# A change to a kernel

A Trainium2 kernel in Tile for eight cores. Each change is traced through the code before it is run; then its result is given, and at the end why.

## The reference

~~~python
import numpy as np
import jax
import jax.numpy as jnp
def _softmax(x, axis=-1):
    return jax.nn.softmax(x, axis=axis)
def _gelu(x):
    return jax.nn.gelu(x, approximate=True)
def _silu(x):
    return jax.nn.silu(x)
def _sigmoid(x):
    return jax.nn.sigmoid(x)
def _layernorm(x, axis=-1, eps=1e-5):
    m = jnp.mean(x, axis=axis, keepdims=True)
    v = jnp.var(x, axis=axis, keepdims=True)
    return (x - m) / jnp.sqrt(v + eps)
def _scatter_add(tgt, idx, src, axis=0):
    return tgt.at[idx].add(src)
def _segment_sum(src, seg, n):
    return jax.ops.segment_sum(src, seg, n)
kernel_name = 'mk_rec_standalone_d1_rec_572006'
def setup_float32(seed: int = 0):
    np.random.seed(seed)
    _w = jnp.asarray
    def _rec_inputs():
        import jax
        import jax.numpy as jnp
        _rk = jax.random.key(0)
        r_x = -0.000520686 + 1.00062 * jax.random.normal(jax.random.fold_in(_rk, 1), (1024, 512), jnp.float32)
        return r_x
    r_x = _rec_inputs()
    def _L0_rec_setup():
        import jax, jax.numpy as jnp
        import numpy as np
        FEATURE_SIZE = 512
        MODEL_SIZE = 512
        EMBEDDING_SIZE = 64
        BATCH = 4096
        key = jax.random.key(0)
        k_x, k_w, k_lw, k_lb = jax.random.split(key, 4)
        x = jax.random.normal(k_x, (BATCH, FEATURE_SIZE), dtype=jnp.float32)
        weight = jax.random.uniform(k_w, (EMBEDDING_SIZE, FEATURE_SIZE, MODEL_SIZE), dtype=jnp.float32)
        bound = 1.0 / np.sqrt(FEATURE_SIZE)
        lin_w = jax.random.uniform(k_lw, (MODEL_SIZE, FEATURE_SIZE), dtype=jnp.float32, minval=-bound, maxval=bound)
        lin_b = jax.random.uniform(k_lb, (MODEL_SIZE,), dtype=jnp.float32, minval=-bound, maxval=bound)
        return {'x': x, 'weight': weight, 'lin_w': lin_w, 'lin_b': lin_b}
    _L0_rec_all = _L0_rec_setup()
    _L0_rec_in = {k: v for k, v in _L0_rec_all.items() if k in ('weight', 'lin_w', 'lin_b', )}
    del _L0_rec_all
    return {
        "r_x": r_x,
        "L0_rec_weight": _L0_rec_in["weight"],
        "L0_rec_lin_w": _L0_rec_in["lin_w"],
        "L0_rec_lin_b": _L0_rec_in["lin_b"],
    }
def reference_float32(r_x, L0_rec_weight, L0_rec_lin_w, L0_rec_lin_b):
    import jax
    import jax.numpy as jnp
    def _L0_rec_ref(x, weight, lin_w, lin_b):
        import jax, jax.numpy as jnp
        import numpy as np
        FEATURE_SIZE = 512
        MODEL_SIZE = 512
        EMBEDDING_SIZE = 64
        BATCH = 4096
        out_lin = x @ lin_w.T + lin_b
        xv = jnp.einsum('bf,efm->bem', x, weight)
        zp = jnp.einsum('bf,efm->bem', jnp.square(x), jnp.square(weight))
        interaction = 0.5 * jnp.sum(jnp.square(xv) - zp, axis=1)
        return out_lin + interaction
    y = _L0_rec_ref(r_x, L0_rec_weight, L0_rec_lin_w, L0_rec_lin_b)
    return y
def setup_inputs():
    return {k: jnp.asarray(v).astype(jnp.bfloat16) for k, v in setup_float32(0).items()}
def reference(**inputs):
    out = reference_float32(**{k: v.astype(jnp.float32) for k, v in inputs.items()})
    return jax.tree.map(lambda v: v.astype(jnp.bfloat16), out)
~~~

## The kernel

This version passes the check below.

~~~python
from concourse import mybir
from concourse.masks import make_identity
BF = mybir.dt.bfloat16
F32 = mybir.dt.float32
ALU = mybir.AluOpType
ACTF = mybir.ActivationFunctionType
ENG = mybir.EngineType
M = 64
E = 64
NB = 8
EC = 8
NC = E // EC
WP = ((4, 5), (6, 7))
POOL_W = (1, 2, 3, 4)
POOL_SQ = (1, 2, 3)
ACT_W = (0, 4, 5, 6, 7)
DVE_W = (0, 5, 6, 7)
def input_shard_spec():
    ax = ("core_a", "core_b", "hbm")
    return {
        "L0_rec_weight": (None, None, ax),
        "L0_rec_lin_w": (ax, None),
        "L0_rec_lin_b": (ax,),
    }
def kernel(tc, ins, outs):
    nc = tc.nc
    x, w, lw, lb = (ins[k] for k in ("r_x", "L0_rec_weight", "L0_rec_lin_w", "L0_rec_lin_b"))
    out = outs[0]
    with (
        tc.sbuf_pool(name="const", bufs=1) as cp,
        tc.sbuf_pool(name="work", bufs=4) as wp,
        tc.sbuf_pool(name="squares", bufs=16) as sp,
        tc.sbuf_pool(name="mid", bufs=8) as mp,
        tc.sbuf_pool(name="w2", bufs=2) as qp,
        tc.sbuf_pool(name="held", bufs=4) as hp,
        tc.psum_pool(name="ps", bufs=7) as pp,
        tc.psum_pool(name="ps1", bufs=1) as pp1,
    ):
        ident = cp.tile([128, 128], BF, name="ident")
        half = cp.tile([128, 128], BF, name="half")
        zt = cp.tile([128, 256], BF, name="zt")
        xb = [cp.tile([128, 512], BF, name=f"xb{t}") for t in range(NB)]
        wt = [cp.tile([128, EC, 4, M], BF, name=f"wt{k}") for k in range(NC)]
        tw = [[cp.tile([128, EC, 2, M], BF, name=f"tw{g}_{i}") for i in range(4)] for g in range(len(WP))]
        lwn = cp.tile([M, 512], BF, name="lwn")
        bias = cp.tile([128, M], BF, name="bias")
        xT = [cp.tile([128, 4, 128], BF, name=f"xT{t}") for t in range(NB)]
        x2T = [cp.tile([128, 4, 128], BF, name=f"x2T{t}") for t in range(NB)]
        sx = [[cp.tile([128, 2, 128], BF, name=f"sx{i}_{j}") for j in range(4)] for i in range(NB // 2)]
        lwT = cp.tile([128, 4, M], BF, name="lwT")
        s2 = cp.tile([128, 4, M], BF, name="s2")
        wacc = cp.tile([128, 4 * M], F32, name="wacc")
        waccp = cp.tile([128, 4 * M], F32, name="waccp")
        sq0 = [cp.tile([128, EC, M], BF, name=f"sq0_{t}") for t in range(NB)]
        qd = [cp.tile([128, EC, M], BF, name=f"qd{i}") for i in range(3)]
        accb = cp.tile([128, 4, M], BF, name="accb")
        r2 = cp.tile([128, NB, M], F32, name="r2")
        res = cp.tile([128, NB, M], BF, name="res")
        every = cp.tile([128, NB, 8, M], BF, name="every")
        lz = pp1.tile([128, NB, M], F32, name="lz")
        tiny = cp.tile([128, 1], F32, name="tiny")
        V = nc.vector
        xv = x.rearrange("(t p) f -> t p f", p=128)
        def load_w(k, a, b):
            nc.sync.dma_start(
                out=wt[k][:, a:b].rearrange("p e c m -> p e (c m)"),
                in_=w[k * EC + a:k * EC + b].rearrange("e (p c) m -> p e (c m)", c=4),
            )
        def load_x(t):
            nc.sync.dma_start(out=xb[t][:], in_=xv[t])
        V.memset(zt[:], 0.0)
        with tc.manual_schedule(engines={ENG.SP}):
            load_x(0)
            load_w(0, 0, 2)
            load_w(0, 2, 4)
            load_x(1)
            load_w(0, 4, 8)
            for t in range(2, NB):
                load_x(t)
            for k in range(1, NC):
                load_w(k, 0, EC)
        make_identity(nc, ident[:])
        nc.gpsimd.tensor_scalar_mul(half[:], ident[:], 0.5)
        clk = {"pe": 11800.0, "dve": 11800.0, "act": 11800.0}
        chains = []
        later = []
        room = [450.0]
        LAT = 200.0
        DEP = 127.0
        def push(ops, ready=None, gate=None, prio=5):
            chains.append([clk["pe"] if ready is None else ready, list(ops), gate, prio])
        def dve_now(cost, ready, fn):
            run_dve(ready)
            fn()
            clk["dve"] = max(clk["dve"], ready) + cost
            return clk["dve"]
        def act_now(cost, ready, fn):
            run_act(ready)
            fn()
            clk["act"] = max(clk["act"], ready) + cost
            return clk["act"]
        def run_dve(until):
            while chains:
                ok = [ch for ch in chains if ch[2] is None or ch[2]()]
                if not ok:
                    return
                hit = [ch for ch in ok if ch[0] <= clk["dve"]]
                ch = min(hit, key=lambda c: c[3]) if hit else min(ok, key=lambda c: c[0])
                start = max(clk["dve"], ch[0])
                if start >= until:
                    return
                cost, fn = ch[1].pop(0)
                fn()
                clk["dve"] = start + cost
                ch[0] = clk["dve"] + DEP
                if not ch[1]:
                    chains.remove(ch)
        def run_act(until):
            while True:
                it = min(later, key=lambda c: c[0]) if later else None
                start = max(clk["act"], it[0]) if it else until
                if start < until:
                    later.remove(it)
                    clk["act"] = start + it[1]
                    it[2](clk["act"])
                elif not (until - clk["act"] > room[0] and until < 1e8 and act_extra()):
                    return
        def tick(dt):
            clk["pe"] += dt
            run_act(clk["pe"])
            run_dve(clk["pe"])
        def drain():
            while later or chains:
                n = len(later) + sum(len(c[1]) for c in chains)
                run_act(1e9)
                run_dve(1e9)
                assert n > len(later) + sum(len(c[1]) for c in chains)
        def transpose_x(t):
            ps = pp.tile([128, 512], F32, name="mm")
            pt = ps[:].bitcast(BF)[:, 0:512].rearrange("p (c b) -> p c b", c=4)
            for c in range(4):
                nc.tensor.transpose(pt[:, c], xb[t][:].rearrange("b (p c) -> b c p", c=4)[:, c, :], ident[:])
            if t == 0:
                V.tensor_copy(xT[t][:, 0:2], pt[:, 0:2])
                nc.scalar.copy(xT[t][:, 2:4], pt[:, 2:4])
            else:
                V.tensor_copy(xT[t][:], pt)
        pend = {t: [] for t in range(NB)}
        seen = set()
        def mms(t, k, dst, a=0, b=EC):
            for c in range(4):
                nc.tensor.matmul(dst, xT[t][:, c, :], wt[k][:, a:b, c, :], start=c == 0, stop=c == 3)
        done = [0] * NB
        quad = {}
        run = []
        ran = []
        def quad_ap(t):
            return qd[t % 3][:]
        def add_square(t, ap, ready):
            p = pend[t]
            p.append(ap)
            if t == NB - 2 and t in seen:
                prev = run[-1] if run else quad_ap(t)
                def more(prev=prev):
                    V.tensor_add(nxt[:], prev, ap)
                nxt = mp.tile([128, EC, M], BF, name="s")
                run.append(nxt[:])
                n = len(run)
                push(
                    [(335, lambda: (more(), ran.append(n)))], ready + LAT,
                    lambda: done[t] == 1 and len(ran) == n - 1, 1,
                )
                return
            if len(p) < 4:
                return
            s = [None, None, None]
            def pair(i):
                def f():
                    s[i] = mp.tile([128, EC, M], BF, name="s")
                    V.tensor_add(s[i][:], p[2 * i], p[2 * i + 1])
                return f
            def both():
                if t in quad:
                    s[2] = mp.tile([128, EC, M], BF, name="s")
                else:
                    quad[t] = s[2] = qd[t % 3]
                V.tensor_add(s[2][:], s[0][:], s[1][:])
                done[t] += 1
            pend[t] = []
            ops = [(335, pair(0)), (335, pair(1)), (335, both)]
            if t in seen:
                push(ops + final_ops(t, s), ready + LAT)
            elif t == NB - 1:
                push(ops + [(202, lambda: V.tensor_add(accb[:], s[2][:, 0:4], s[2][:, 4:8]))], ready + LAT)
            else:
                push(ops, ready + LAT)
            seen.add(t)
        def square(t, src, ready, cost=478):
            sq = sp.tile([128, EC, M], BF, name="sq")
            end = act_now(cost, ready, lambda: nc.scalar.activation(sq[:], src, ACTF.Square))
            add_square(t, sq[:], end)
        def std(t, k):
            ps = pp.tile([128, EC, M], F32, name="mm")
            mms(t, k, ps[:])
            square(t, ps[:], clk["pe"] + 1052 + LAT)
        def sums_x(i, eng):
            a1, a2 = xT[2 * i], xT[2 * i + 1]
            S1, S2, S3, S4 = sx[i]
            return [
                (202, lambda: eng.tensor_add(S1[:], a2[:, 0:2], a2[:, 2:4])),
                (202, lambda: eng.tensor_sub(S3[:], a1[:, 0:2], a2[:, 0:2])),
                (202, lambda: eng.tensor_sub(S2[:], S1[:], a1[:, 0:2])),
                (202, lambda: eng.tensor_sub(S4[:], a1[:, 2:4], S2[:])),
            ]
        def sums_w(g):
            ka, kb = WP[g]
            T1, T2, T3, T4 = tw[g]
            b1, b2 = wt[ka], wt[kb]
            return [
                (602, lambda: V.tensor_sub(T1[:], b2[:, :, 0:2], b1[:, :, 0:2])),
                (602, lambda: V.tensor_sub(T3[:], b2[:, :, 2:4], b2[:, :, 0:2])),
                (602, lambda: V.tensor_sub(T2[:], b2[:, :, 2:4], T1[:])),
                (602, lambda: V.tensor_sub(T4[:], b1[:, :, 2:4], T2[:])),
            ]
        def block(i, on_step):
            t1, t2 = 2 * i, 2 * i + 1
            S1, S2, S3, S4 = sx[i]
            st = [{} for _ in WP]
            def bank(g, nm):
                st[g][nm] = pp.tile([128, EC, M], F32, name="mm")
            def prod(g, nm, lhs, lc, rhs, rc, first):
                ps = st[g][nm]
                for c in range(2):
                    nc.tensor.matmul(
                        ps[:], lhs[:, lc + c, :], rhs[:, :, rc + c, :], start=first and c == 0, stop=c == 1,
                        skip_group_check=True,
                    )
            def snap(g, bk, nm):
                st[g][nm] = mp.tile([128, EC, M], F32, name="snap")
                st[g][nm + "t"] = act_now(
                    478, clk["pe"] + 526 + LAT, lambda: nc.scalar.copy(st[g][nm][:], st[g][bk][:])
                )
            def combine(g, bk, nm, t):
                c = mp.tile([128, EC, M], BF, name="cm")
                end = dve_now(
                    602, max(st[g][nm + "t"], clk["pe"]) + LAT,
                    lambda: V.tensor_add(c[:], st[g][bk][:], st[g][nm][:]),
                )
                def sq_of(e):
                    sq = sp.tile([128, EC, M], BF, name="sq")
                    nc.scalar.activation(sq[:], c[:], ACTF.Square)
                    add_square(t, sq[:], e)
                later.append([end + LAT, 520, sq_of])
            late = []
            def step():
                tick(526)
                for f in late:
                    f()
                late.clear()
                on_step()
            G = range(len(WP))
            for g in G:
                bank(g, "A")
                prod(g, "A", xT[t1], 0, wt[WP[g][0]], 0, True)
                snap(g, "A", "a")
                step()
            for g in G:
                bank(g, "B")
                prod(g, "B", S3, 0, tw[g][2], 0, True)
                step()
            for g in G:
                prod(g, "A", S2, 0, tw[g][1], 0, False)
                snap(g, "A", "b")
                step()
            bank(0, "C")
            prod(0, "C", xT[t1], 2, wt[WP[0][0]], 2, True)
            step()
            late.append(lambda: combine(0, "C", "a", t1))
            for g in G:
                prod(g, "A", S1, 0, tw[g][0], 0, False)
                snap(g, "A", "u")
                step()
            bank(1, "C")
            prod(1, "C", xT[t1], 2, wt[WP[1][0]], 2, True)
            late.append(lambda: combine(0, "B", "u", t2))
            step()
            for g in G:
                prod(g, "A", S4, 0, wt[WP[g][1]], 2, False)
                square(t1, st[g]["A"][:], clk["pe"] + 526 + LAT)
                late.append((lambda: combine(1, "B", "u", t2)) if g == 0 else (lambda: combine(1, "C", "a", t1)))
                step()
            for g in G:
                prod(g, "B", xT[t2], 2, tw[g][3], 0, False)
                late.append(lambda g=g: combine(g, "B", "b", t2))
                step()
        def wsum_ops(k, q, eng, wa, first):
            h = qp.tile([128, 4, 4 * M], BF, name="wh" + ("v" if eng is V else "p"))
            h2 = qp.tile([128, 2, 4 * M], BF, name="wh2" + ("v" if eng is V else "p"))
            ops = [
                (602, lambda: eng.tensor_add(h[:], q[0][:], q[1][:])),
                (335, lambda: eng.tensor_add(h2[:], h[:, 0:2], h[:, 2:4])),
            ]
            if first:
                return ops + [(335, lambda: eng.tensor_add(wa[:], h2[:, 0], h2[:, 1]))]
            h3 = qp.tile([128, 4 * M], BF, name="wh3" + ("v" if eng is V else "p"))
            return ops + [
                (202, lambda: eng.tensor_add(h3[:], h2[:, 0], h2[:, 1])),
                (335, lambda: eng.tensor_add(wa[:], wa[:], h3[:])),
            ]
        def pool_wsq(k):
            wk = wt[k][:].rearrange("p e c m -> p e (c m)")
            q = [wp.tile([128, 4, 4 * M], BF, name="wqp") for _ in range(2)]
            for j in range(2):
                nc.gpsimd.tensor_mul(q[j][:], wk[:, 4 * j:4 * j + 4], wk[:, 4 * j:4 * j + 4])
            pool_sum(k, q)
        def pool_sum(k, q):
            for _, f in wsum_ops(k, q, nc.gpsimd, waccp, k == POOL_W[0]):
                f()
        act_q = [(k, j) for k in ACT_W for j in range(2)]
        wsd = [0]
        held = {}
        def act_extra():
            if not act_q or clk["act"] < (15500 if act_q[0][0] else 13500) + 1600 * act_q[0][0]:
                return False
            k, j = act_q.pop(0)
            if j == 0:
                act_extra.q = [(hp if k in POOL_W else wp).tile([128, 4, 4 * M], BF, name="wq") for _ in range(2)]
            wk = wt[k][:].rearrange("p e c m -> p e (c m)")
            nc.scalar.activation(act_extra.q[j][:], wk[:, 4 * j:4 * j + 4], ACTF.Square)
            clk["act"] += 947
            end = clk["act"]
            if j == 1 and k in DVE_W:
                ops = wsum_ops(k, act_extra.q, V, wacc, k == DVE_W[0])
                ops[-1] = (335, lambda f=ops[-1][1]: (f(), wsd.__setitem__(0, wsd[0] + 1)))
                n = DVE_W.index(k)
                push(ops, end + LAT, lambda: wsd[0] == n)
            elif j == 1:
                held[k] = act_extra.q
            return True
        def final_ops(t, s):
            r = {}
            def eight():
                r["e"] = mp.tile([128, EC, M], BF, name="s")
                V.tensor_add(r["e"][:], s[2][:], quad[t][:])
            def halves():
                r["h"] = wp.tile([128, 4, M], BF, name="h")
                V.tensor_add(r["h"][:], r["e"][:, 0:4], r["e"][:, 4:8])
            def red():
                r["r"] = wp.tile([128, M], F32, name="r")
                V.tensor_reduce(
                    r["r"][:], r["h"][:].rearrange("p e m -> p m e"), axis=mybir.AxisListType.X, op=ALU.add
                )
            def scale():
                V.scalar_tensor_tensor(
                    out=r2[:, t], in0=r["r"][:], scalar=0.5, in1=bias[:], op0=ALU.mult, op1=ALU.add
                )
                done[t] += 1
            return [(335, eight), (202, halves), (335, red), (135, scale)]
        ov = out.rearrange("(t p) n -> p t n", p=128)
        def send(cc, sem, a, b):
            ev = every[:, a:b]
            cc.remote_dma_broadcast_einops(ev, res[:, a:b], remote_sem=sem, repeat="R p t f -> S p t R f")
            cc.wait_inc(sem, 16, acquire=[ev])
            nc.sync.dma_start(out=ov[:, a:b, :], in_=ev.rearrange("p t r m -> p t (r m)"))
        def finish(cc, sem, a, b):
            V.tensor_add(res[:, a:b], r2[:, a:b], lz[:, a:b])
            send(cc, sem, a, b)
        with tc.manual_schedule(engines={ENG.PE, ENG.Activation, ENG.DVE, ENG.Pool}):
            nc.scalar.activation(tiny[:], zt[:, 0:1], ACTF.Square)
            nc.scalar.dma_start(out=lwn[:], in_=lw[:, :])
            nc.scalar.dma_start(out=bias[:], in_=lb[None, :].to_broadcast([128, M]))
            def warm(n):
                for _ in range(n):
                    nc.tensor.matmul(
                        lz[:].rearrange("p t m -> p (t m)")[:, 0:256], zt[:, 0:128], zt[:], start=True, stop=True
                    )
            warm(9)
            transpose_x(0)
            for t in range(NB):
                ps = pp.tile([128, EC, M], F32, name="mm")
                if t == 0:
                    warm(2)
                    mms(t, 0, ps[:, 0:2], 0, 2)
                    mms(t, 0, ps[:, 2:4], 2, 4)
                    transpose_x(1)
                    mms(t, 0, ps[:, 4:8], 4, 8)
                else:
                    for u in {1: (2,), 2: (3, 4)}.get(t, (t + 2,)):
                        if u < NB:
                            transpose_x(u)
                    mms(t, 0, ps[:])
                end = act_now(
                    478, clk["pe"] + 1700 + LAT,
                    lambda: nc.scalar.activation(sq0[t][:], ps[:], ACTF.Square),
                )
                if t < NB - 1:
                    add_square(t, sq0[t][:], end)
                if t == 3:
                    push(sums_x(0, V))
                tick((2100, 2000, 1300)[min(t, 2)])
                nc.gpsimd.tensor_mul(x2T[t][:], xT[t][:], xT[t][:])
            psl = pp.tile([128, 512], F32, name="mm")
            pl = psl[:].bitcast(BF)[:, 0:4 * M].rearrange("p (c m) -> p c m", c=4)
            for c in range(4):
                nc.tensor.transpose(
                    pl[:, c], lwn[:].rearrange("m (p c) -> m c p", c=4)[:, c, :], ident[0:M, 0:M]
                )
            V.tensor_copy(lwT[:], pl)
            for k in POOL_SQ:
                pool_wsq(k)
                for _, f in sums_x(POOL_SQ.index(k) + 1, nc.gpsimd):
                    f()
            def nothing():
                pass
            with tc.collective(replica_groups=[list(range(8))], shared_outs=[every[:]], sems=4) as cc:
                for i in range(NB // 2):
                    t1, t2 = 2 * i, 2 * i + 1
                    if i < 3:
                        for k in (1, 2, 3):
                            for t in (t1, t2):
                                std(t, k)
                                if i == 0 and k == 1:
                                    push(sums_w(t), (23500, 26800)[t])
                                tick(1052)
                        if i == 1:
                            for k in POOL_W[3:]:
                                pool_sum(k, held.pop(k))
                        if i == 2:
                            wsm = qp.tile([128, 4 * M], F32, name="wsm")
                            push([
                                (335, lambda: V.tensor_add(wsm[:], wacc[:], waccp[:])),
                                (202, lambda: V.tensor_scalar_mul(s2[:].rearrange("p c m -> p (c m)"), wsm[:], -0.5)),
                            ], clk["pe"] + 2500, lambda: wsd[0] == len(DVE_W))
                        room[0] = 900.0
                        block(i, nothing)
                        room[0] = 450.0
                        continue
                    count = [0]
                    def skinny():
                        u = count[0]
                        count[0] += 1
                        if u >= NB:
                            return
                        clk["pe"] += 264
                        for c in range(4):
                            nc.tensor.matmul(lz[:, u], xT[u][:, c, :], lwT[:, c, :], start=c == 0, stop=False)
                        for c in range(4):
                            nc.tensor.matmul(lz[:, u], x2T[u][:, c, :], s2[:, c, :], start=False, stop=c == 3)
                    def send_part(sem, a, b):
                        assert all(d == 3 for d in done[a:b]), done
                        finish(cc, cc.sems[sem], a, b)
                    def on_step():
                        skinny()
                        if count[0] == 5:
                            push([(290, lambda: send_part(0, 0, 4))], clk["pe"] + 300, lambda: min(done[0:4]) == 3)
                        if count[0] == 8:
                            push([(203, lambda: send_part(1, 4, 6))], clk["pe"] + 300, lambda: min(done[4:6]) == 3)
                    block(i, on_step)
                    for k in (1, 2, 3):
                        std(t1, k)
                        tick(1052)
                    fin_b = pp.tile([128, 512], F32, name="mm")
                    fin = [fin_b[:, M * j:M * j + M] for j in range(2)]
                    pre = wp.tile([128, 2, M], F32, name="pre")
                    push([(203, lambda: V.tensor_add(
                        pre[:], lz[:, t1:NB], bias[:].unsqueeze(1).to_broadcast([128, 2, M])
                    ))])
                    h6 = wp.tile([128, 4, M], BF, name="h")
                    push(
                        [(202, lambda: V.tensor_add(h6[:], run[3][:, 0:4], run[3][:, 4:8]))],
                        clk["pe"] + 1300, lambda: len(ran) == 4, 1,
                    )
                    def fin_sum(j, parts):
                        for n, p in enumerate(parts):
                            nc.tensor.matmul(fin[j], half[:], p, start=n == 0, stop=n == len(parts) - 1)
                    s01 = mp.tile([128, EC, M], BF, name="s")
                    h01 = wp.tile([128, 4, M], BF, name="h")
                    sq = [sp.tile([128, EC, M], BF, name="sq") for _ in range(3)]
                    for k in (1, 2):
                        ps = pp.tile([128, EC, M], F32, name="mm")
                        mms(t2, k, ps[:])
                        end = act_now(
                            478, clk["pe"] + 1052 + LAT,
                            lambda: nc.scalar.activation(sq[k - 1][:], ps[:], ACTF.Square),
                        )
                        if k == 1:
                            push([
                                (335, lambda: V.tensor_add(s01[:], sq0[t2][:], sq[0][:])),
                                (202, lambda: V.tensor_add(h01[:], s01[:, 0:4], s01[:, 4:8])),
                            ], end + LAT, None, 2)
                        tick(1052)
                    drain()
                    for a in (0, 4):
                        ps = pp.tile([128, EC, M], F32, name="mm")
                        mms(t2, 3, ps[:, a:a + 4], a, a + 4)
                        nc.scalar.activation(sq[2][:, a:a + 4], ps[:, a:a + 4], ACTF.Square)
                        if a == 0:
                            fin_sum(0, [h6[:, e] for e in range(4)])
                            V.tensor_add(res[:, t1], pre[:, 0], fin[0])
                            send(cc, cc.sems[2], t1, t2)
                    parts = [accb[:, e] for e in range(4)] + [sq[1][:, e] for e in range(8)]
                    parts += [h01[:, e] for e in range(4)] + [sq[2][:, e] for e in range(8)]
                    fin_sum(1, parts)
                    V.tensor_add(res[:, t2], pre[:, 1], fin[1])
                    send(cc, cc.sems[3], t2, NB)
~~~

## The check

Each version is built for the chip and then run in the instruction-level simulator with its race detector on. The run must end, and the outputs must be finite and agree with the reference within bounds. A version can fail by a data race, a semaphore race, a deadlock, NaN or inf, wrong values, a read of memory that it has not written, or a refusal by the build. The simulator fills memory that was never written with NaN and refuses most reads of bytes that still belong to an earlier tile. Tile gives a tile its slot at its first write; tiles of one tag take their slots in the order in which the code first writes them, while other ready work may be reordered; a deadlock over slots is found when the kernel is built. The race detector takes semaphore waits and drains, with what follows from them, as order. Queue order serves between TensorE's matmuls and transposes, except in the row-tile case below; on another engine it does not order a compute instruction's write after an earlier compute instruction's read, whatever the distance. It also counts as data races, when nothing orders them, two engines on one PSUM bank and 32-partition quadrant, reads included; two matmuls from different row tiles of one tiling mode into one bank and quadrant; and two Pool instructions in which different Q7 cores both read or both write the same 16 partitions, the cores being counted from each operand's start partition. A wait on an engine's compute instruction covers its earlier compute instructions. Most reads of SBUF or PSUM bytes last written under another tensor's name are refused, padding included.

## Change 1, to the kernel above

~~~diff
--- before.py
+++ after.py
@@ -11,10 +11,10 @@
 EC = 8
 NC = E // EC
 WP = ((4, 5), (6, 7))
-POOL_W = (1, 2, 3, 4)
-POOL_SQ = (1, 2, 3)
-ACT_W = (0, 4, 5, 6, 7)
-DVE_W = (0, 5, 6, 7)
+POOL_W = (4, 5, 6, 7)
+POOL_SQ = (5, 6, 7)
+ACT_W = (0, 1, 2, 3, 4)
+DVE_W = (0, 1, 2, 3)
 def input_shard_spec():
     ax = ("core_a", "core_b", "hbm")
     return {
@@ -51,8 +51,9 @@
         s2 = cp.tile([128, 4, M], BF, name="s2")
         wacc = cp.tile([128, 4 * M], F32, name="wacc")
         waccp = cp.tile([128, 4 * M], F32, name="waccp")
-        sq0 = [cp.tile([128, EC, M], BF, name=f"sq0_{t}") for t in range(NB)]
-        qd = [cp.tile([128, EC, M], BF, name=f"qd{i}") for i in range(3)]
+        sq0 = cp.tile([128, EC, M], BF, name="sq0")
+        qd = [cp.tile([128, EC, M], BF, name=f"qd{i}") for i in range(NB)]
+        xp = [cp.tile([128, 4, 128], BF, name=f"xp{t}") for t in range(NB // 2)]
         accb = cp.tile([128, 4, M], BF, name="accb")
         r2 = cp.tile([128, NB, M], F32, name="r2")
         res = cp.tile([128, NB, M], BF, name="res")
@@ -69,16 +70,20 @@
         def load_x(t):
             nc.sync.dma_start(out=xb[t][:], in_=xv[t])
         V.memset(zt[:], 0.0)
-        with tc.manual_schedule(engines={ENG.SP}):
+        def loads():
             load_x(0)
             load_w(0, 0, 2)
             load_w(0, 2, 4)
             load_x(1)
             load_w(0, 4, 8)
-            for t in range(2, NB):
+            load_w(1, 0, EC)
+            load_w(2, 0, EC)
+            load_x(2)
+            load_x(3)
+            for k in range(3, NC):
+                load_w(k, 0, EC)
+            for t in range(4, NB):
                 load_x(t)
-            for k in range(1, NC):
-                load_w(k, 0, EC)
         make_identity(nc, ident[:])
         nc.gpsimd.tensor_scalar_mul(half[:], ident[:], 0.5)
         clk = {"pe": 11800.0, "dve": 11800.0, "act": 11800.0}
@@ -88,7 +93,18 @@
         LAT = 200.0
         DEP = 127.0
         def push(ops, ready=None, gate=None, prio=5):
-            chains.append([clk["pe"] if ready is None else ready, list(ops), gate, prio])
+            ch = [clk["pe"] if ready is None else ready, list(ops), gate, prio]
+            chains.append(ch)
+            return ch
+        def force(ch):
+            while ch[1]:
+                cost, fn = ch[1].pop(0)
+                start = max(clk["dve"], ch[0])
+                fn()
+                clk["dve"] = start + cost
+                ch[0] = clk["dve"] + DEP
+            if ch in chains:
+                chains.remove(ch)
         def dve_now(cost, ready, fn):
             run_dve(ready)
             fn()
@@ -142,9 +158,13 @@
                 nc.tensor.transpose(pt[:, c], xb[t][:].rearrange("b (p c) -> b c p", c=4)[:, c, :], ident[:])
             if t == 0:
                 V.tensor_copy(xT[t][:, 0:2], pt[:, 0:2])
-                nc.scalar.copy(xT[t][:, 2:4], pt[:, 2:4])
+                V.tensor_copy(xT[t][:, 2:4], pt[:, 2:4])
             else:
-                V.tensor_copy(xT[t][:], pt)
+                dve_now(331, clk["pe"] + LAT, lambda: V.tensor_copy(xT[t][:], pt))
+            nc.gpsimd.tensor_mul(x2T[t][:], xT[t][:], xT[t][:])
+        def transpose_x_by_dma(t):
+            nc.gpsimd.tensor_copy(xp[t - 4][:], xb[t][:].rearrange("b (p c) -> b c p", c=4))
+            nc.sync.dma_start_transpose(out=xT[t][:], in_=xp[t - 4][:].rearrange("b c p -> b (c p)"))
         pend = {t: [] for t in range(NB)}
         seen = set()
         def mms(t, k, dst, a=0, b=EC):
@@ -155,7 +175,7 @@
         run = []
         ran = []
         def quad_ap(t):
-            return qd[t % 3][:]
+            return qd[t][:]
         def add_square(t, ap, ready):
             p = pend[t]
             p.append(ap)
@@ -183,7 +203,7 @@
                 if t in quad:
                     s[2] = mp.tile([128, EC, M], BF, name="s")
                 else:
-                    quad[t] = s[2] = qd[t % 3]
+                    quad[t] = s[2] = qd[t]
                 V.tensor_add(s[2][:], s[0][:], s[1][:])
                 done[t] += 1
             pend[t] = []
@@ -317,10 +337,9 @@
             for _, f in wsum_ops(k, q, nc.gpsimd, waccp, k == POOL_W[0]):
                 f()
         act_q = [(k, j) for k in ACT_W for j in range(2)]
-        wsd = [0]
-        held = {}
+        wsd = [0, 0]
         def act_extra():
-            if not act_q or clk["act"] < (15500 if act_q[0][0] else 13500) + 1600 * act_q[0][0]:
+            if not act_q or clk["act"] < (13500, 15700, 17300, 19700, 21300)[act_q[0][0]]:
                 return False
             k, j = act_q.pop(0)
             if j == 0:
@@ -335,7 +354,8 @@
                 n = DVE_W.index(k)
                 push(ops, end + LAT, lambda: wsd[0] == n)
             elif j == 1:
-                held[k] = act_extra.q
+                pool_sum(k, act_extra.q)
+                wsd[1] += 1
             return True
         def final_ops(t, s):
             r = {}
@@ -365,7 +385,8 @@
         def finish(cc, sem, a, b):
             V.tensor_add(res[:, a:b], r2[:, a:b], lz[:, a:b])
             send(cc, sem, a, b)
-        with tc.manual_schedule(engines={ENG.PE, ENG.Activation, ENG.DVE, ENG.Pool}):
+        with tc.manual_schedule(engines={ENG.PE, ENG.Activation, ENG.DVE, ENG.Pool, ENG.SP}):
+            loads()
             nc.scalar.activation(tiny[:], zt[:, 0:1], ACTF.Square)
             nc.scalar.dma_start(out=lwn[:], in_=lw[:, :])
             nc.scalar.dma_start(out=bias[:], in_=lb[None, :].to_broadcast([128, M]))
@@ -376,65 +397,79 @@
                     )
             warm(9)
             transpose_x(0)
-            for t in range(NB):
-                ps = pp.tile([128, EC, M], F32, name="mm")
-                if t == 0:
-                    warm(2)
-                    mms(t, 0, ps[:, 0:2], 0, 2)
-                    mms(t, 0, ps[:, 2:4], 2, 4)
-                    transpose_x(1)
-                    mms(t, 0, ps[:, 4:8], 4, 8)
-                else:
-                    for u in {1: (2,), 2: (3, 4)}.get(t, (t + 2,)):
-                        if u < NB:
-                            transpose_x(u)
-                    mms(t, 0, ps[:])
-                end = act_now(
-                    478, clk["pe"] + 1700 + LAT,
-                    lambda: nc.scalar.activation(sq0[t][:], ps[:], ACTF.Square),
-                )
-                if t < NB - 1:
-                    add_square(t, sq0[t][:], end)
-                if t == 3:
-                    push(sums_x(0, V))
-                tick((2100, 2000, 1300)[min(t, 2)])
-                nc.gpsimd.tensor_mul(x2T[t][:], xT[t][:], xT[t][:])
-            psl = pp.tile([128, 512], F32, name="mm")
-            pl = psl[:].bitcast(BF)[:, 0:4 * M].rearrange("p (c m) -> p c m", c=4)
-            for c in range(4):
-                nc.tensor.transpose(
-                    pl[:, c], lwn[:].rearrange("m (p c) -> m c p", c=4)[:, c, :], ident[0:M, 0:M]
-                )
-            V.tensor_copy(lwT[:], pl)
+            ps = pp.tile([128, EC, M], F32, name="mm")
+            warm(2)
+            mms(0, 0, ps[:, 0:2], 0, 2)
+            mms(0, 0, ps[:, 2:4], 2, 4)
+            transpose_x(1)
+            mms(0, 0, ps[:, 4:8], 4, 8)
+            clk["pe"] = 14100.0
+            square(0, ps[:], clk["pe"] + LAT)
+            std(1, 0)
+            tick(1000)
+            def stds(i, ks):
+                for k in ks:
+                    for t in (2 * i, 2 * i + 1):
+                        std(t, k)
+                        tick(1052)
+            def lin_transpose():
+                psl = pp.tile([128, 512], F32, name="mm")
+                pl = psl[:].bitcast(BF)[:, 0:4 * M].rearrange("p (c m) -> p c m", c=4)
+                for c in range(4):
+                    nc.tensor.transpose(
+                        pl[:, c], lwn[:].rearrange("m (p c) -> m c p", c=4)[:, c, :], ident[0:M, 0:M]
+                    )
+                dve_now(198, clk["pe"] + LAT, lambda: V.tensor_copy(lwT[:], pl))
+            stds(0, (1, 2))
+            push(sums_x(0, V))
+            transpose_x(2)
+            tick(264)
+            std(0, 3)
+            tick(1052)
+            transpose_x(3)
+            tick(264)
+            std(1, 3)
+            tick(1052)
+            lin_transpose()
+            push(sums_w(0), 22800, None, 2)
+            push(sums_w(1), 26000, None, 2)
+            push(sums_x(1, V), 25000)
             for k in POOL_SQ:
                 pool_wsq(k)
-                for _, f in sums_x(POOL_SQ.index(k) + 1, nc.gpsimd):
-                    f()
+                if k == 5:
+                    for t in range(4, NB):
+                        transpose_x_by_dma(t)
+                if k == 6:
+                    for t in range(4, NB):
+                        nc.gpsimd.tensor_mul(x2T[t][:], xT[t][:], xT[t][:])
+                    for f in (2, 3):
+                        for _, g in sums_x(f, nc.gpsimd):
+                            g()
             def nothing():
                 pass
+            def plain_block(i):
+                room[0] = 900.0
+                block(i, nothing)
+                room[0] = 450.0
+            stds(1, range(4))
             with tc.collective(replica_groups=[list(range(8))], shared_outs=[every[:]], sems=4) as cc:
-                for i in range(NB // 2):
-                    t1, t2 = 2 * i, 2 * i + 1
-                    if i < 3:
-                        for k in (1, 2, 3):
-                            for t in (t1, t2):
-                                std(t, k)
-                                if i == 0 and k == 1:
-                                    push(sums_w(t), (23500, 26800)[t])
-                                tick(1052)
-                        if i == 1:
-                            for k in POOL_W[3:]:
-                                pool_sum(k, held.pop(k))
-                        if i == 2:
-                            wsm = qp.tile([128, 4 * M], F32, name="wsm")
-                            push([
-                                (335, lambda: V.tensor_add(wsm[:], wacc[:], waccp[:])),
-                                (202, lambda: V.tensor_scalar_mul(s2[:].rearrange("p c m -> p (c m)"), wsm[:], -0.5)),
-                            ], clk["pe"] + 2500, lambda: wsd[0] == len(DVE_W))
-                        room[0] = 900.0
-                        block(i, nothing)
-                        room[0] = 450.0
-                        continue
+                plain_block(0)
+                stds(2, range(4))
+                plain_block(1)
+                wsm = qp.tile([128, 4 * M], F32, name="wsm")
+                wsc = push([
+                    (335, lambda: V.tensor_add(wsm[:], wacc[:], waccp[:])),
+                    (202, lambda: V.tensor_scalar_mul(s2[:].rearrange("p c m -> p (c m)"), wsm[:], -0.5)),
+                ], clk["pe"] + 4000, lambda: wsd == [len(DVE_W), 1])
+                plain_block(2)
+                i, t1, t2 = 3, 6, 7
+                std(t1, 0)
+                tick(1052)
+                ps0 = pp.tile([128, EC, M], F32, name="mm")
+                mms(t2, 0, ps0[:])
+                act_now(478, clk["pe"] + 1052 + LAT, lambda: nc.scalar.activation(sq0[:], ps0[:], ACTF.Square))
+                tick(1052)
+                if True:
                     count = [0]
                     def skinny():
                         u = count[0]
@@ -455,6 +490,8 @@
                             push([(290, lambda: send_part(0, 0, 4))], clk["pe"] + 300, lambda: min(done[0:4]) == 3)
                         if count[0] == 8:
                             push([(203, lambda: send_part(1, 4, 6))], clk["pe"] + 300, lambda: min(done[4:6]) == 3)
+                    assert wsd == [len(DVE_W), 1], wsd
+                    force(wsc)
                     block(i, on_step)
                     for k in (1, 2, 3):
                         std(t1, k)
@@ -485,7 +522,7 @@
                         )
                         if k == 1:
                             push([
-                                (335, lambda: V.tensor_add(s01[:], sq0[t2][:], sq[0][:])),
+                                (335, lambda: V.tensor_add(s01[:], sq0[:], sq[0][:])),
                                 (202, lambda: V.tensor_add(h01[:], s01[:, 0:4], s01[:, 4:8])),
                             ], end + LAT, None, 2)
                         tick(1052)
~~~

### Trace

1. The diff, hunk by hunk.
 - Constants: `POOL_W` becomes (4,5,6,7), `POOL_SQ` (5,6,7), `ACT_W` (0,1,2,3,4), `DVE_W` (0,1,2,3). They select who squares each weight chunk and who sums into `wacc` or `waccp`.
 - Tiles: `sq0` becomes one tile, `qd` grows from 3 to 8, and four `xp` tiles are new.
 - SP loads move into `loads()`, with w1, w2, x2, x3, w3..w7, x4..x7 as the new tail, inside the manual schedule.
 - `push` returns its chain, and `force` is new.
 - `transpose_x` copies on DVE only and issues the Pool `x2T` product itself. `transpose_x_by_dma` is new (Pool copy, SP DMA transpose).
 - `quad_ap` and `both` use `qd[t]`.
 - `act_extra` has new thresholds; `held` goes, and `pool_sum` is called directly, counted in `wsd[1]`.
 - The main order is rewritten: t=0,1 with k=0..3, then Pool work, then pairs 1 and 2, then block 3. `s01` reads the single `sq0`.

2. SP order. x0, the first half of w0, x1, the rest of w0, w1, w2, x2, x3, w3..w7, x4..x7, then four transposes. Each load fills its own bufs=1 tile, so no load waits for a slot. The transposes wait for `xp[t - 4]`, which Pool copies from `xb[4..7]`, loaded earlier on SP. No cycle is visible there.

3. DMA transpose operand. `xp[b, c, p] = xb[b, 4p+c]`, viewed as `b (c p)`, so out[p, c, b] is x[b, 4p+c], the layout that the PE path gives. The dtype is 2 bytes, the destination is SBUF, the partition count is 128, and the issuer is SP. The Trainium skill's DMA page asks for HWDGE, a 2-byte dtype, an SBUF destination and partitions in multiples of 16; all hold. All four are on one queue, so two transposing streams do not arise. Closed by `nc.sync.dma_start_transpose(...)` being the only transposing call.

4. `qd[t]`. Eight separate tiles replace rotation by `t % 3`; each is written once in `both` and read by `final_ops` of the same t. For t=6, `quad_ap(6)` is `qd[6]`, and the running sum waits on `done[t] == 1`. Closed by `quad[t] = s[2] = qd[t]`. Growth is 5 KiB for `qd` and 4 KiB for `xp`, less 7 KiB for `sq0`, about 2 KiB per partition.

5. `sq0` is only for t=7, k=0: written through `act_now(... activation(sq0[:], ps0[:], ...))` and read by `s01`. It no longer has readers in other t. t=7 does not lose four terms: block 3 gives `pend[7]` its four combined squares, which go to `accb`.

6. Chunk coverage. ACT squares 0..4 and Pool squares 5..7; DVE sums 0..3 and Pool sums 4..7. All eight chunks are covered once. The order of Pool's sums is left: `pool_sum` passes `first` as `k == POOL_W[0]`, which is now k == 4. Only for k=4 does the last step read `eng.tensor_add(wa[:], h2[:, 0], h2[:, 1])`. For k=5, 6, 7 it is `eng.tensor_add(wa[:], wa[:], h3[:])`, which reads `waccp`. Before the change the first was k=1, also the first entry of `POOL_SQ`. Now k=4 comes from `act_extra`. Question: does `act_extra` reach (4,1) before the loop `for k in POOL_SQ`?

7. The emission clock by hand, with room 450 and extras costing 947.
 - `clk["pe"] = 14100`. `square(0, ...)` has ready 14300. ACT is 11800, below 13500, so there is no extra. ACT becomes 14778.
 - `std(1, 0)`: ready 15352, gap 574, extra (0,0) to 15725, then ACT 16203. PE 15100.
 - `std(0, 1)`: ready 16352, gap 149, none. ACT 16830. PE 16152.
 - `std(1, 1)`: ready 17404, gap 574, extra (0,1) to 17777, ACT 18255. PE 17204.
 - `std(0, 2)`: ready 18456, gap 201, none. ACT 18934. PE 18256.
 - `std(1, 2)`: ready 19508, gap 574, extra (1,0) to 19881, ACT 20359. PE 19308, then 19572 after `transpose_x(2)`.
 - `std(0, 3)`: ready 20824, gap 465, extra (1,1) to 21306, ACT 21784. PE 20624, then 20888.
 - `std(1, 3)`: ready 22140, gap 356, none. ACT 22618. PE 21940.
 The ticks call `run_act(clk["pe"])` with PE behind ACT, so they add none. `lin_transpose` calls only `dve_now`, which does not run `run_act`.

8. At `for k in POOL_SQ`, `act_q` therefore still begins with (2,0). Four extras are done, k=0 and k=1; `pool_sum(4, ...)` has not been emitted. The margin is wide: six more extras are needed before (4,1) is finished, and (4,0) also needs ACT at 21300 or later.

9. What the loop then emits. `pool_wsq(5)` squares two halves into `wqp`, then calls `pool_sum(5, q)` with `first` False: h, h2, h3, and `tensor_add(waccp, waccp, h3)`. Does anything write `waccp` earlier? Its only writers are the two last steps of `wsum_ops` with `wa = waccp`; there is no memset of it. The first access to `waccp` is thus a read of a bufs=1 `const` tile that nothing has written.

10. Can scheduling rescue it? Pool is in the manual schedule, so Pool runs in the order of emission: sums 5, 6, 7, and only later 4. Dependence tracking cannot put a later write before an earlier read either. The fault holds on every schedule.

11. What follows from it. When (4,1) later fires in `stds(1, range(4))` or after, `pool_sum(4)` overwrites `waccp` with chunk 4 only. That removes the NaN, but also loses chunks 5..7, so `s2` would miss those squares and the result would be wrong as well. Both come after the unwritten read.

12. The remaining places. `force(wsc)` runs a chain left over before block 3, behind `assert wsd == [len(DVE_W), 1]`; two ungated pairs follow before it, so ACT has many gaps for the six extras. `x2T[4..7]` is issued on Pool after the DMA transposes and reads `xT`, which those wrote. `lz` keeps its bank. The `wqp` tag has four slots and each Pool chunk takes two, freed by its own `h` sum on Pool, so no slot cycle shows there. The two `tw` sums are pushed before block 0 reads them. The full slot count of `mp` over the new order cannot be closed briefly; no cycle was found in it.

13. Weighing. The read of `waccp` by the sum of chunk 5 is certain, and is met early, before the collective begins. The dropped chunks would give wrong values, but only at the end. NaN on the way is another name for the same event, yet its source is memory never written. The forecast is a failure as a read of unwritten memory.

Verdict before the run: it reads memory that it has not written, or goes out of bounds (chance of passing: 3 in 100).

### Result

The version read memory that it had not written, or went out of bounds.

~~~text
concourse.bass_interp.WorkerFailure: Worker process crashed during simulation: 1 (exit code 1), 2 (exit code 1), 3 (exit code 1), 4 (exit code 1), 5 (exit code 1), 6 (exit code 1), 7 (exit code 1), 8 (exit code 1)
Worker 1 raised RuntimeError: Attempt to read data for sbuf tensor waccp_182 (id: 70) accessed memory that's uninitialized
(The other workers' errors are in this exception's `raised`, and on stderr.)
~~~

## Trying a fix

Steps 6 to 10 found this fault. The `waccp_182` of the message is the tile `waccp`, first read by the `wa[:]` add of chunk 5. A repair can mark the first emitted Pool sum, `POOL_SQ[0]`, as the one that only writes.

~~~diff
--- before.py
+++ after.py
@@ -335,5 +335,5 @@
             pool_sum(k, q)
         def pool_sum(k, q):
-            for _, f in wsum_ops(k, q, nc.gpsimd, waccp, k == POOL_W[0]):
+            for _, f in wsum_ops(k, q, nc.gpsimd, waccp, k == POOL_SQ[0]):
                 f()
         act_q = [(k, j) for k in ACT_W for j in range(2)]
~~~

Chunk 5 now writes `waccp` without reading it, and chunks 6, 7 and 4 add to it in Pool's emission order, so no square is dropped. Chunk 4 takes one more `wh3p` tile and chunk 5 one fewer, all of them on Pool, so no slot cycle should arise. The early stop may have hidden a fault in the DMA transposes, in the late `tw` sums or in the sends; these are the remaining risk, and a pass is more likely. Chance of passing: 80 in 100.

The patched version passed the check.

The pass confirms that every read of `waccp` now follows a write and that the outputs agree; the patched version was not run on a chip. It cures the fault: chunk 5 initialises, and chunks 6, 7 and 4 add to it. No wait is added, and nothing of the change is given up. The run also met the DMA transposes, late `tw` sums and sends that the forecast left open, and found no fault in them.

## Why change 1 failed

The rule that decides the case is in the code: as no memset clears `waccp`, the first sum emitted into it must be the one that writes it without reading it. That an unwritten read fails the run is the check's own rule.

Before the change `POOL_W[0]` and `POOL_SQ[0]` were both 1, and the sum of the held chunk 4 was emitted after the loop `for k in POOL_SQ`, so the initialising sum came first.

A chip would be harmed, by the code though not run: chunk 4's later initialising sum overwrites `waccp`, so chunks 5, 6 and 7 drop out of `wsm` and `s2`, whatever the memory held at first.

The trace in hindsight. The forecast was right. Step 9 decided it, resting on the emission count of steps 7 and 8; the recount there agrees, four extras (chunks 0 and 1) before the Pool loop.

Step 5 holds: `combine(0, "B", "u", t2)`, `combine(1, "B", "u", t2)` and the two `combine(g, "B", "b", t2)` give `pend[7]` four squares, and the single `sq0` is read only for t=7. One phrase of step 4 is too wide: not every `qd[t]` is "read by `final_ops` of the same t". `qd[6]` is read by the running sum, as the step itself adds, and `qd[7]` by the sum into `accb`. The forecast does not rest on it.

Step 11's overwrite is in the failing version's code and absent from the patched version. Step 12 left the `mp` slot count open; the patched version's pass closes that for the build and the simulator, as it does the DMA transposes there.

To carry over. When a change moves one chunk of an accumulation to another producer, check that the chunk chosen to initialise the accumulator is still the first one emitted on the accumulating engine, not merely the first in a tuple.
